# A change to a kernel

A Trainium2 kernel in raw Bass. Each change is traced through the code before it is run; then its result is given, and at the end why.

## The inputs

From the reference program:

~~~python
kernel_name = 'mk_audio_tower_d1_tok_audfeat256_r4_84e5c6'
~~~

The reference program's inputs, by name, type and shape:

~~~text
x: float32 [32, 256, 64]
L0_tok_w: float32 [64]
L0_tok_b: float32 [1]
L0_attn_Wq: float32 [64, 64]
L0_attn_bq: float32 [64]
L0_attn_Wk: float32 [64, 64]
L0_attn_bk: float32 [64]
L0_attn_Wv: float32 [64, 64]
L0_attn_bv: float32 [64]
L0_attn_Wo: float32 [64, 64]
L0_attn_bo: float32 [64]
L0_ffn_gamma: float32 [64]
L0_ffn_beta: float32 [64]
L0_ffn_Wr: float32 [64, 8]
L0_ffn_br: float32 [8]
L0_ffn_W1: float32 [8, 64, 128]
L0_ffn_b1: float32 [8, 128]
L0_ffn_W2: float32 [8, 128, 64]
L0_ffn_b2: float32 [8, 64]
~~~

## The kernel

This version passes the check below. Parts that the changes do not touch are left out, as marked.

~~~python
import concourse.bass as bass
from concourse import mybir
from concourse.alu_op_type import AluOpType as ALU
from contextlib import ExitStack
def audio_tower_kernel(
    nc: bass.Bass,
    x: bass.AP,
    tok_w: bass.AP,
    tok_b: bass.AP,
    Wq: bass.AP,
    bq: bass.AP,
    Wk: bass.AP,
# ... lines 13 to 26 left out
):
# ... lines 28 to 31 left out
    B, N, D = x.shape
    S = out.shape[1]
    P = 128
    T = N // P
    R = 2
    Q = S // R
    NE, HID = W1.shape[0], W1.shape[2]
    UB = 4
    UNITS = B // UB
    TU = UB * T
    C = 2 * S
    G = 4
    MB = 3
    VX = D + 2
    SCALE = float(D) ** -0.5
    EPS = 1e-5
    STAT = 6
    x_rows = x.rearrange("b (p t) d -> p b (t d)", t=T)
    out_rows = out.rearrange("b (p r) d -> p b (r d)", r=R)
    mixd = nc.dram_tensor("mixd", (UNITS, 2 * NE, C), fp32).ap()
    scored = nc.dram_tensor("scored", (UNITS, UB * N), fp32).ap()
    rdend = nc.dram_tensor("rdend", (UNITS, 2 * G, Q), fp32).ap()
    rstd2d = nc.dram_tensor("rstd2d", (UNITS, 2 * G, Q), fp32).ap()
    ctx = ExitStack()
    with ctx:
        def sb(name, shape, dt=fp32):
            return ctx.enter_context(nc.sbuf_tensor(name, shape, dt))
        def sem(name):
            return ctx.enter_context(nc.semaphore(name))
        ident = sb("ident", [P, P])
# ... lines 62 to 67 stand in the diff
        falling = sb("falling", [Q, NE])
        tok_col = sb("tok_col", [D, 2])
        wb_bc = sb("wb_bc", [P, D + 1])
        w_bc, b_col = wb_bc[:, 0:D], wb_bc[:, D:D + 1]
        bo_col = sb("bo_col", [P, 1])
# ... lines 73 to 88 left out
        gamma_col = sb("gamma_col", [P, 1])
        beta_col = sb("beta_col", [D, 1])
        wr_raw = sb("wr_raw", [P, NE])
        wr_bd = sb("wr_bd", [P, 2, NE])
        br_bc = sb("br_bc", [Q, NE])
# ... lines 94 to 99 stand in the diff
        w2_sb = sb("w2_sb", [HID, NE, D])
        b2_nat = sb("b2_nat", [NE, 2 * D])
        b2_col = sb("b2_col", [P, NE])
        X = sb("X", [P, B, T * D])
        xw = [sb(f"xw{i}", [P, TU, D]) for i in range(2)]
# ... lines 105 to 119 left out
        XZ = [sb(f"XZ{i}", [P, TU, D]) for i in range(2)]
# ... lines 121 to 123 left out
        pick = [sb(f"pick{i}", [P, TU, S]) for i in range(2)]
        H = sb("H", [P, UNITS, C])
        zT = [sb(f"zT{i}", [P, C]) for i in range(2)]
        qT = sb("qT", [P, 2, S])
        kT = sb("kT", [P, 2, S])
        v = [sb(f"v{i}", [Q, 2, R, 2, VX]) for i in range(2)]
        nmax = [sb(f"nmax{i}", [Q, 2 * R]) for i in range(2)]
        E = [sb(f"E{i}", [Q, 2, R, S]) for i in range(2)]
        den = [sb(f"den{i}", [Q, 2, 2, R]) for i in range(2)]
        rden = sb("rden", [Q, 2 * G])
        rden_q = sb("rden_q", [Q, 2 * G])
        rden_qk = sb("rden_qk", [Q, 2 * G])
        rdenT = sb("rdenT", [2 * G, Q])
        rdbc = sb("rdbc", [P, C])
        ET = [sb(f"ET{i}", [Q, 2, R * S]) for i in range(2)]
        OT = sb("OT", [P, C])
        attn = sb("attn", [P, C])
        sq2 = sb("sq2", [P, C])
        veps2 = sb("veps2", [Q, 2 * G])
        rstd2 = sb("rstd2", [Q, 2 * G])
        rstd2T = sb("rstd2T", [2 * G, Q])
        rbc2 = sb("rbc2", [P, C])
        uT = sb("uT", [P, UNITS, C])
        lg = sb("lg", [Q, 2 * G, NE])
        is1 = sb("is1", [Q, 2 * G, NE])
        pr1 = sb("pr1", [Q, 2 * G, NE])
        top2 = sb("top2", [Q, 2 * G])
        is2 = sb("is2", [Q, 2 * G, NE])
        pr2 = sb("pr2", [Q, 2 * G, NE])
        sel2 = sb("sel2", [Q, 2 * G, NE])
        gap = sb("gap", [Q, 2 * G])
        tanh = sb("tanh", [Q, 2 * G])
        lean = sb("lean", [Q, 2 * G, NE])
        mix = sb("mix", [Q, 2 * G, NE])
        mT = sb("mT", [2 * NE, C])
        mb = [sb(f"mb{i}", [P, NE, C]) for i in range(MB)]
        hid = [sb(f"hid{i}", [HID, 2, C]) for i in range(4)]
        ye = [sb(f"ye{i}", [P, C]) for i in range(4)]
        acc = [sb(f"acc{i}", [P, C]) for i in range(4)]
        warm = sb("warm", [HID, 1])
        y = [sb(f"y{i}", [Q, 2, 2, R, D]) for i in range(4)]
        PD = [ctx.enter_context(nc.psum_tensor(f"PD{i}", [P, 2, 512], fp32)) for i in range(4)]
        z_ps = hT_ps = OT_ps = PD[0][:, 0, 0:C]
        tie_ps = PD[0][:, 1, 0:3 * P]
        rank_ps = [PD[0][:, 1, 3 * P + TU * i:3 * P + TU * (i + 1)] for i in range(2)]
        qk_ps, ET_ps = PD[1][:, :, 0:2 * S], PD[1][0:Q, :, 0:R * S]
        S_ps, v_ps = [PD[1 + i][0:Q, :, 0:R * S] for i in range(2)], PD[2][0:Q, :, 0:2 * R * VX]
        scoreT_ps = PD[2][0:TU, 0, 0:P]
        bank2 = [u % 2 if u < UNITS - 2 else 1 for u in range(UNITS)]
        c2_ps = [PD[3][:, b, 0:C] for b in bank2]
        var2_ps = [PD[3][0:Q, b, C:C + 2 * G] for b in bank2]
        rstd2T_ps = [PD[3][0:2 * G, b, C:C + Q] for b in bank2]
        rdenT_ps = [PD[3][0:2 * G, (u + 1) % 2, C:C + Q] for u in range(UNITS - 1)] + [PD[0][0:2 * G, 0, C:C + Q]]
        hid_ps = [PD[2], PD[1]]
        y_ps = [PD[3][:, 0, 0:C], PD[0][:, 0, 0:C]]
        mT_ps = PD[0][0:2 * NE, 1, 0:C]
        back_ps = PD[3][0:Q, 1, :]
        last_ps = [PD[3][0:Q, 1, 0:2 * P], PD[2][0:Q, 0, 0:2 * P]]
        line0_ps = PD[1][:, :, :]
        wb_ps = PD[2][:, 1, 0:D + 1]
        def scratch(i):
            return PD[0][0:Q, 1, i * 64:(i + 1) * 64].rearrange("p (g e) -> p g e", e=NE)
        lg_ps, sel1_s, lg2_s, both_s, diff_s = (scratch(i) for i in range(5))
        top1_s, pm1_s, pm2_s = (PD[0][0:Q, 1, 320 + 8 * i:328 + 8 * i] for i in range(3))
        fall_s = PD[0][0:Q, 1, C:C + NE]
        wqT_ps, wkT_ps, woT_ps = PD[3][:, 0, 0:D], PD[3][:, 0, D:2 * D], PD[3][0:D, 0, 2 * D:3 * D]
# ... lines 190 to 197 stand in the diff
        pool_prep, pe_prep, act_prep, dve_prep = sem("pool_prep"), sem("pe_prep"), sem("act_prep"), sem("dve_prep")
        xw0_ok, line0_ok = sem("xw0_ok"), sem("line0_ok")
        xw_ok, sc_ok, scoreTp_ok, scoreT_ok, scored_ok = (
            sem("xw_ok"), sem("sc_ok"), sem("scoreTp_ok"), sem("scoreT_ok"), sem("scored_ok"))
        expneg_ok, gate_ok, xg_ok, cmp_ok, pick_ok = sem("expneg_ok"), sem("gate_ok"), sem("xg_ok"), sem("cmp_ok"), sem("pick_ok")
        srow_in = [sem(f"srow_in{i}") for i in range(2)]
        hTp_ok, hT_ok = sem("hTp_ok"), sem("hT_ok")
        stat_ok, spread_ok, inv_ok, xz_ok, zp_ok, z_ok = (
            sem("stat_ok"), sem("spread_ok"), sem("inv_ok"), sem("xz_ok"), sem("zp_ok"), sem("z_ok"))
        SPREAD = 8
        qkp_ok, vp_ok, q_ok, k_ok, v_ok = sem("qkp_ok"), sem("vp_ok"), sem("q_ok"), sem("k_ok"), sem("v_ok")
        S_ok, max_ok, exp_ok, ETp_ok, ET_ok, OTp_ok, OT_ok = (
            sem("S_ok"), sem("max_ok"), sem("exp_ok"), sem("ETp_ok"), sem("ET_ok"), sem("OTp_ok"), sem("OT_ok"))
        rd_step, rdenTp_ok, rdenT_ok, rdend_ok, rd_in, attn_ok, h1_ok = (
            sem("rd_step"), sem("rdenTp_ok"), sem("rdenT_ok"), sem("rdend_ok"), sem("rd_in"), sem("attn_ok"), sem("h1_ok"))
        c2p_ok, sq2_ok, var2p_ok, veps2_ok, rstd2_ok = sem("c2p_ok"), sem("sq2_ok"), sem("var2p_ok"), sem("veps2_ok"), sem("rstd2_ok")
        rstd2Tp_ok, rstd2T_ok, rstd2d_ok, rb2_in, u_ok = (
            sem("rstd2Tp_ok"), sem("rstd2T_ok"), sem("rstd2d_ok"), sem("rb2_in"), sem("u_ok"))
        lgp_ok, top, tanh_ok, mTp_ok, mT_ok, mixd_ok = (
            sem("lgp_ok"), sem("top"), sem("tanh_ok"), sem("mTp_ok"), sem("mT_ok"), sem("mixd_ok"))
        mb_in = [[sem(f"mb_in{i}_{h}") for h in range(2)] for i in range(MB)]
        TOP = 17
        hidp_ok, hid_ok, yp_ok, ye_ok, acc_ok = sem("hidp_ok"), sem("hid_ok"), sem("yp_ok"), sem("ye_ok"), sem("acc_ok")
        backp_ok, y_ok = sem("backp_ok"), sem("y_ok")
        stored = [sem(f"stored{i}") for i in range(4)]
        last_ok, last_y_ok = [sem(f"last_ok{i}") for i in range(2)], sem("last_y_ok")
# ... lines 224 to 229 left out
        def cols(pr, qt=0, n=1):
            c0 = pr * S + qt * Q
            return slice(c0, c0 + n * Q)
        halves = [slice(p * D, (p + 1) * D) for p in range(2)]
# ... lines 234 to 238 left out
        def read_mix(queue, n, half):
# ... lines 240 to 243 left out
            for i, p in enumerate(halves):
# ... lines 245 to 248 left out
        def _(sp):
# ... lines 250 to 252 left out
            for p in halves:
# ... lines 254 to 258 left out
            def write_scores(u):
                sp.wait_ge(scoreT_ok, u)
# ... lines 261 to 267 left out
            def spread(dst, line, done):
                for i, p in enumerate(halves):
                    sp.dma_start(dst[p, :], line[i * G:(i + 1) * G, :].rearrange("g q -> (g q)").partition_broadcast(D))\
                        .then_inc(done, 16)
            def write_den(u):
                sp.wait_ge(rdenT_ok, u + 1)
# ... lines 274 to 279 left out
            def write_std2(u):
                sp.wait_ge(rstd2T_ok, u + 1)
                sp.dma_start(rstd2d[u], rstd2T[:, :]).then_inc(rstd2d_ok, 16)
            def read_std2(u):
                sp.wait_ge(rstd2d_ok, 16 * (u + 1))
                if u >= 1:
                    sp.wait_ge(u_ok, u)
                spread(rbc2, rstd2d[u], rb2_in)
# ... lines 288 to 294 left out
            for p in halves:
# ... lines 296 to 300 left out
            for p in halves:
                sp.dma_start(wr_raw[p, :], Wr).then_inc(ffn_in, 16)
# ... lines 303 to 305 left out
            for p in halves:
                sp.dma_start(w1_raw[p, :, :], W1.rearrange("e d h -> d e h")).then_inc(w1_in, 16)
            for p in halves:
                sp.dma_start(gamma_col[p, :], gamma.unsqueeze(1)).then_inc(late_in, 16)
# ... lines 310 to 349 left out
            for pr, done in enumerate((y_ok, last_y_ok)):
# ... lines 351 to 357 left out
        def _(pool):
# ... lines 359 to 365 left out
            pool.iota(row_no[:, :], pattern=[[1, R], [R, Q]], base=0, channel_multiplier=0,
                      allow_small_or_imprecise_dtypes=True).then_inc(pool_prep, 1)
            pool.affine_select(out=ident[:, :], in_=ident[:, :], compare_op=ALU.not_equal, fill=1.0,
# ... lines 369 to 372 left out
            def weigh(u):
# ... lines 374 to 376 left out
                pool.tensor_tensor(xw[u % 2][:, :, :], X[:, tile(u), :].rearrange("p b (t d) -> p (b t) d", d=D),
                                   w_bc[:, None, :].to_broadcast([P, TU, D]), ALU.mult).then_inc(xw_ok, 1)
            def apply_gate(u):
# ... lines 380 to 384 left out
                pool.tensor_tensor(x_u, x_u, gate[u % 2][:, :, None].to_broadcast([P, TU, D]), ALU.mult).then_inc(xg_ok, 1)
            def inverse_std(u):
# ... lines 387 to 389 left out
                pool.tensor_tensor(inner[:, :], st[:, :, 2], st[:, :, 5], ALU.add).then_inc(spread_ok, 1)
                pool.wait_ge(spread_ok, done + 1)
                pool.tensor_tensor(apart2[:, :], apart[:, :], apart[:, :], ALU.mult).then_inc(spread_ok, 1)
                pool.wait_ge(gate_ok, 2 * u + 1)
                pool.tensor_tensor(plus2[:, :], one_plus[u % 2][:, :], one_plus[u % 2][:, :], ALU.mult).then_inc(spread_ok, 1)
                pool.wait_ge(spread_ok, done + 4)
                pool.tensor_scalar(eps_g[:, :], plus2[:, :], 4.0 * EPS, 1e30, ALU.mult, ALU.min).then_inc(spread_ok, 1)
                pool.wait_ge(spread_ok, done + 5)
                pool.tensor_tensor(outer[:, :], apart2[:, :], eps_g[:, :], ALU.add).then_inc(spread_ok, 1)
                pool.wait_ge(spread_ok, done + 6)
                pool.tensor_scalar(outer16[:, :], outer[:, :], 16.0, None, ALU.mult).then_inc(spread_ok, 1)
                pool.wait_ge(spread_ok, done + 7)
                pool.tensor_tensor(spread64[:, :], outer16[:, :], inner[:, :], ALU.add).then_inc(spread_ok, 1)
# ... lines 403 to 406 left out
            def normalise(u):
# ... lines 408 to 411 left out
                pool.tensor_tensor(XZ[u % 2][:, :, :], x_u, inv[:, :, None].to_broadcast([P, TU, D]), ALU.mult).then_inc(xz_ok, 1)
            def inverse_std2(u):
                pool.wait_ge(veps2_ok, u + 1)
                if u >= 1:
                    pool.wait_ge(rstd2Tp_ok, u)
                pool.tensor_tensor(rstd2[:, :], veps2[:, :], neg_half[0:Q, :], ALU.pow).then_inc(rstd2_ok, 1)
            def scale_out(u):
                pool.wait_ge(OT_ok, u + 1)
                pool.wait_ge(rd_in, 32 * (u + 1))
                if u >= 1:
                    pool.wait_ge(h1_ok, u)
                pool.tensor_tensor(attn[:, :], OT[:, :], rdbc[:, :], ALU.mult).then_inc(attn_ok, 1)
            def residual(u):
                pool.wait_ge(attn_ok, u + 1)
                pool.wait_ge(hT_ok, u + 1)
                pool.tensor_tensor(H[:, u, :], H[:, u, :], attn[:, :], ALU.add).then_inc(h1_ok, 1)
            def gather(k):
                n, e = divmod(k, NE)
                pool.wait_ge(ye_ok, k + 1)
                if e == 0:
                    pool.wait_ge(h1_ok, n + 1)
# ... lines 433 to 436 left out
                pool.tensor_tensor(acc[n % 4][:, :], H[:, n, :] if e == 0 else acc[n % 4][:, :], ye[k % 4][:, :], ALU.add)\
# ... lines 438 to 466 left out
            for i in range(4):
# ... lines 468 to 472 left out
                pool.tensor_tensor(acc[3][:, S:C], acc[3][:, S:C], ye[i][:, S:C], ALU.add).then_inc(last_ok[1], 1)
        @block.scalar
        def _(act):
# ... lines 476 to 480 left out
            def centre_weights():
                act.wait_ge(w_in, 48)
                for i, w in enumerate((wq_nat, wk_nat, wv_nat)):
                    if i >= 1:
                        act.wait_ge(flat_ok, i)
                    act.activation(flat[:, :], w[:, 0, :], ACT.Copy, scale=-1.0 / D,
                                   accum_out=neg_mean[:, i:i + 1]).then_inc(flat_ok, 1)
                for i, w in enumerate((wq_nat, wk_nat, wv_nat)):
                    act.wait_ge(flat_ok, i + 1)
                    act.activation(w_cen[i][:, :, :], w[:, :, :], ACT.Identity, bias=neg_mean[:, i:i + 1]).then_inc(cen_ok, 1)
            def prepare_attn():
                act.wait_ge(pe_prep, 1)
                act.wait_ge(dve_prep, 2)
                act.activation(woT[:, :], woT_ps, ACT.Copy).then_inc(act_prep, 1)
                for i, p in enumerate(halves):
                    act.activation(wq_bd[p, p], wqT_ps[p, :], ACT.Copy)
                    act.activation(wk_bd[p, p], wkT_ps[p, :], ACT.Copy)
                    act.activation(wv_bd[p, i, D:D + 1], wqT_ps[p, 0:1], ACT.Copy)
                    act.activation(wv_bd[p, i, D + 1:VX], wkT_ps[p, 0:1], ACT.Copy)
                act.wait_ge(pe_prep, 2)
                for i, p in enumerate(halves):
                    act.activation(wv_bd[p, i, 0:D], wv_ps[p, :], ACT.Copy)
                act.activation(vbias[:, 0:D], bv_ps, ACT.Copy).then_inc(act_prep, 1)
                act.activation(bq_col[:, :], bq_raw[:, :], ACT.Copy, scale=SCALE).then_inc(act_prep, 1)
# ... lines 505 to 511 stand in the diff
                    act.wait_ge(gate_ok, 2 * u)
                act.activation(expneg[:, :], score[u % 3][:, :], ACT.Exp, scale=-1.0).then_inc(expneg_ok, 1)
            def copy_scoreT(u):
                act.wait_ge(scoreTp_ok, u)
                if u >= 2:
                    act.wait_ge(scored_ok, 16 * (u - 1))
                act.activation(scoreT[:, :], scoreT_ps, ACT.Copy).then_inc(scoreT_ok, 1)
            def copy_denT(u):
                act.wait_ge(rdenTp_ok, u + 1)
                if u >= 1:
                    act.wait_ge(rdend_ok, 16 * u)
                act.activation(rdenT[:, :], rdenT_ps[u], ACT.Copy).then_inc(rdenT_ok, 1)
            def copy_std2T(u):
                act.wait_ge(rstd2Tp_ok, u + 1)
                if u >= 1:
                    act.wait_ge(rstd2d_ok, 16 * u)
                act.activation(rstd2T[:, :], rstd2T_ps[u], ACT.Copy).then_inc(rstd2T_ok, 1)
            def copy_hT(u):
                act.wait_ge(hTp_ok, u + 1)
                if u == 0:
                    act.wait_ge(bo_in, 32)
                act.activation(H[:, u, :], hT_ps, ACT.Identity, bias=bo_col[:, 0:1]).then_inc(hT_ok, 1)
            def copy_z(u):
                act.wait_ge(zp_ok, u + 1)
                if u >= 2:
                    act.wait_ge(vp_ok, u - 1)
                act.activation(zT[u % 2][:, :], z_ps, ACT.Copy, scale=float(D) ** 0.5).then_inc(z_ok, 1)
            def copy_q(u):
# ... lines 540 to 542 left out
                act.activation(qT[:, :, :], qk_ps[:, :, 0:S], ACT.Identity, bias=bq_col[:, 0:1], scale=SCALE).then_inc(q_ok, 1)
            def copy_k(u):
                act.activation(kT[:, :, :], qk_ps[:, :, S:2 * S], ACT.Identity, bias=bk_col[:, 0:1]).then_inc(k_ok, 1)
            def softmax(u, pr, ps=range(2)):
# ... lines 547 to 550 left out
                for p in ps:
                    act.wait_ge(max_ok, 4 * u + 2 * pr + p + 1)
                    for qt in range(R):
                        last = act.activation(E[pr][:, p, qt, :], S_ps[pr][:, p, qt * S:(qt + 1) * S], ACT.Exp,
                                              bias=nmax[pr][:, p * R + qt:p * R + qt + 1], scale=1.0,
                                              accum_out=den[u % 2][:, p, pr, qt:qt + 1])
                    if p == 1:
                        last.then_inc(exp_ok, 1)
            def copy_ET(u, pr):
# ... lines 560 to 562 left out
                act.activation(ET[pr][:, :, :], ET_ps, ACT.Copy).then_inc(ET_ok, 1)
            def copy_OT(u):
# ... lines 565 to 567 left out
                if u >= 1:
                    act.wait_ge(attn_ok, u)
                act.activation(OT[:, :], OT_ps, ACT.Copy).then_inc(OT_ok, 1)
            def squares2(u):
                act.wait_ge(c2p_ok, u + 1)
                if u >= 1:
                    act.wait_ge(var2p_ok, u)
                act.activation(sq2[:, :], c2_ps[u], ACT.Square, scale=((1.0 + EPS) / D) ** 0.5).then_inc(sq2_ok, 1)
            def gap_tanh(n):
                act.wait_ge(top, TOP * n + 13)
                act.activation(tanh[:, :], gap[:, :], ACT.Tanh, scale=0.5).then_inc(tanh_ok, 1)
            def copy_mT(n):
                act.wait_ge(mTp_ok, n + 1)
                if n >= 1:
                    act.wait_ge(mixd_ok, 16 * n)
                act.activation(mT[:, :], mT_ps, ACT.Copy, scale=0.5).then_inc(mT_ok, 1)
            def gelu(k):
# ... lines 585 to 588 left out
                act.activation(hid[k % 4][:, :, :], hid_ps[k % 2][:, :, 0:C], ACT.Gelu,
                               bias=b1_eff[:, e:e + 1]).then_inc(hid_ok, 1)
            def copy_y(n):
# ... lines 592 to 594 left out
                for pr in range(2):
                    last = act.activation(y[n % 4][:, pr, :, :, :].rearrange("q p r d -> q r p d"),
                                          back_ps.rearrange("q (a r p d) -> q a r p d", a=2, r=R, p=2)[:, pr],
                                          ACT.Copy)
                last.then_inc(y_ok, 1)
            def copy_last_y():
                act.wait_ge(backp_ok, UNITS)
                act.wait_ge(stored[3], 16 * (UNITS // 4 - 1))
                act.activation(y[3][:, 0, :, :, :].rearrange("q p r d -> q r p d"),
                               last_ps[0].rearrange("q (r p d) -> q r p d", r=R, p=2), ACT.Copy).then_inc(y_ok, 1)
# ... lines 605 to 610 left out
            for s in range(UNITS):
                if (u := unit(s, 1)) is not None:
                    copy_ET(u, 0)
                copy_z(s)
                if (u := unit(s, -2)) is not None:
                    copy_scoreT(u)
                if (u := unit(s, 3)) is not None:
# ... lines 618 to 623 stand in the diff
                    exp_neg(u)
                if (u := unit(s, -4)) is not None:
                    load_x(act, u)
                if (u := unit(s, 1)) is not None:
                    copy_denT(u)
# ... lines 629 to 683 left out
        def _(pe):
            def prepare_attn():
                pe.wait_ge(attn_in, 16 * N_ATTN)
                pe.wait_ge(cen_ok, 3)
                pe.transpose(wqT_ps, w_cen[0][:, :, :].rearrange("o c d -> o (c d)"), ident[0:D, 0:D])
                pe.transpose(wkT_ps, w_cen[1][:, :, :].rearrange("o c d -> o (c d)"), ident[0:D, 0:D])
                pe.transpose(woT_ps, wo_nat[:, :], ident[0:D, 0:D]).then_inc(pe_prep, 1)
                pe.wait_ge(act_prep, 1)
                pe.matmul(wv_ps, w_cen[2][:, :, :].rearrange("o c d -> o (c d)"), woT[:, :], start=True, stop=True)
                pe.matmul(bv_ps, bv_col[:, 0:1].to_broadcast([D, Q]), woT[:, :], start=True, stop=True)\
                    .then_inc(pe_prep, 1)
            def expert_bias(e0, e1):
                pe.wait_ge(rdenT_ok, 1)
                pe.wait_ge(ffn_in, 16 * N_FFN)
                pe.wait_ge(w1_in, 16 * N_W1)
                for e in range(e0, e1):
                    pe.matmul(w1b_ps[:, e:e + 1], w1_raw[0:D, e, :], beta_col[:, :], start=True, stop=True)
            def prepare_ffn():
# ... lines 702 to 707 stand in the diff
                    last = pe.transpose(line0_ps[:, g // 4, (g % 4) * P:(g % 4 + 1) * P],
                                        score[0][:, g:g + 1].to_broadcast([P, P]), ident[:, :])
                    if g % 4 == 3:
                        last.then_inc(line0_ok, 1)
            def turn_score(u):
                pe.wait_ge(sc_ok, 2 * u + 2)
                if u >= 2:
                    pe.wait_ge(scoreT_ok, u - 1)
                if u >= 3:
                    pe.wait_ge(exp_ok, 2 * (u - 2))
                pe.transpose(scoreT_ps, score[u % 3][:, :], ident[:, :]).then_inc(scoreTp_ok, 1)
            def select_z(u, pr):
# ... lines 720 to 725 left out
                for t in range(T):
                    for p in range(2):
                        g = (2 * pr + p) * T + t
                        last = pe.matmul(z_ps[halves[p], cols(pr, 0, R)], XZ[u % 2][:, g, :], pick[u % 2][:, g, :],
                                         start=(t == 0), stop=(t == T - 1))
                if pr == 1:
                    last.then_inc(zp_ok, 1)
            def select(u, pr):
                pe.wait_ge(xg_ok, u + 1)
                pe.wait_ge(z_ok, u + 1)
                for t in range(T):
                    for p in range(2):
                        b = 2 * pr + p
                        last = pe.matmul(hT_ps[halves[p], cols(pr, 0, R)], X[:, u * UB + b, t * D:(t + 1) * D],
                                         pick[u % 2][:, b * T + t, :], start=(t == 0), stop=(t == T - 1))
                if pr == 1:
                    last.then_inc(hTp_ok, 1)
# ... lines 743 to 749 stand in the diff
                pe.transpose(rstd2T_ps[u], rstd2[:, :], ident[0:Q, 0:Q]).then_inc(rstd2Tp_ok, 1)
            def project(u):
                pe.wait_ge(z_ok, u + 1)
                if u == 0:
                    pe.wait_ge(act_prep, 3)
                else:
                    pe.wait_ge(ET_ok, 2 * u)
                for i, w in enumerate((wq_bd, wk_bd)):
                    for pr in range(2):
                        for p in range(2):
                            last = pe.matmul(qk_ps[halves[p ^ pr], pr, i * S:(i + 1) * S], w[halves[p], halves[p]],
                                             zT[u % 2][halves[p], cols(pr, 0, R)], start=True, stop=True)
                last.then_inc(qkp_ok, 1)
            def values(u):
                pe.wait_ge(scoreT_ok, min(u + 2, UNITS - 1))
                if u >= 1:
                    pe.wait_ge(exp_ok, 2 * u)
                for pr in range(2):
                    for qt in range(R):
                        last = pe.matmul(v_ps[:, pr, qt * 2 * VX:(qt + 1) * 2 * VX], zT[u % 2][:, cols(pr, qt)],
                                         wv_bd[:, :, :].rearrange("p a c -> p (a c)"), start=True, stop=True)
                last.then_inc(vp_ok, 1)
            def scores(u, pr):
# ... lines 773 to 776 left out
                for qt in range(R):
                    for p in range(2):
                        last = pe.matmul(S_ps[pr][:, p, qt * S:(qt + 1) * S], qT[halves[p ^ pr], pr, qt * Q:(qt + 1) * Q],
                                         kT[halves[p ^ pr], pr, :], start=True, stop=True)
                last.then_inc(S_ok, 1)
            def turn_exp(u, pr):
                pe.wait_ge(exp_ok, 2 * u + pr + 1)
# ... lines 784 to 786 left out
                for p in range(2):
                    for kt in range(R):
                        for qt in range(R):
                            last = pe.transpose(ET_ps[:, p, kt * S + qt * Q:kt * S + (qt + 1) * Q],
                                                E[pr][:, p, qt, kt * Q:(kt + 1) * Q], ident[0:Q, 0:Q])
                last.then_inc(ETp_ok, 1)
            def attend(u, pr):
# ... lines 794 to 799 left out
                for kt in range(R):
                    for p in range(2):
                        last = pe.matmul(OT_ps[halves[p], cols(pr, 0, R)], v[u % 2][:, pr, kt, p, 0:D],
                                         ET[pr][:, p, kt * S:(kt + 1) * S], start=(kt == 0), stop=(kt == R - 1))
                last.then_inc(OTp_ok, 1)
            def centre2(u):
# ... lines 806 to 820 stand in the diff
                pe.wait_ge(u_ok, n + 1)
                if n == 0:
                    pe.wait_ge(dve_prep, 8)
                else:
                    pe.wait_ge(mT_ok, n)
                for g in range(G):
                    last = pe.matmul(lg_ps[:, 2 * g:2 * g + 2, :], uT[:, n, g * Q:(g + 1) * Q],
                                     wr_bd[:, :, :].rearrange("p a e -> p (a e)"), start=True, stop=True)
                last.then_inc(lgp_ok, 1)
            def turn_mix(n):
                pe.wait_ge(top, TOP * (n + 1))
                for g in range(G):
                    last = pe.transpose(mT_ps[:, g * Q:(g + 1) * Q],
                                        mix[:, 2 * g:2 * g + 2, :].rearrange("q a e -> q (a e)"), ident[0:Q, 0:Q])
                last.then_inc(mTp_ok, 1)
            def hidden(k):
                n, e = divmod(k, NE)
                if k == 0:
                    pe.wait_ge(act_prep, 4)
                    pe.wait_ge(w2_in, 16)
                    pe.wait_ge(exp_ok, 2 * UNITS)
                if k == 1:
                    pe.wait_ge(ET_ok, 2 * UNITS)
                if k >= 2:
                    pe.wait_ge(hid_ok, k - 1)
# ... lines 846 to 859 stand in the diff
                if k >= 2:
                    pe.wait_ge(ye_ok, k - 1)
                for p in range(2):
                    last = pe.matmul(y_ps[k % 2][halves[p], :], w2_sb[:, e, :], hid[k % 4][:, p, :], start=True, stop=True)
                last.then_inc(yp_ok, 1)
# ... lines 865 to 871 stand in the diff
                    last = pe.transpose(back_ps[:, g * P:(g + 1) * P], acc[n % 4][:, g * Q:(g + 1) * Q], ident[:, :])
                last.then_inc(backp_ok, 1)
            pe.wait_ge(pool_prep, 4)
            pe.wait_ge(tok_in, 32)
            pe.transpose(wb_ps[:, 0:D], tok_col[:, 0:1].to_broadcast([D, P]), ident[0:D, 0:D])
            pe.transpose(wb_ps[:, D:D + 1], tok_col[0:1, 1:2].to_broadcast([1, P]), ident[0:1, 0:1]).then_inc(wbp_ok, 1)
# ... lines 878 to 880 left out
            for s in range(UNITS):
# ... lines 882 to 884 left out
                select_z(s, 1)
                if (u := unit(s, -2)) is not None:
                    turn_score(u)
                if (u := unit(s, 3)) is not None:
# ... lines 889 to 894 stand in the diff
                if (u := unit(s, 1)) is not None:
                    turn_den(u)
                project(s)
                if (u := unit(s, 2)) is not None:
# ... lines 899 to 913 left out
                if s == 1:
                    expert_bias(4, 6)
                if (u := unit(s, 1)) is not None and s < UNITS - 1:
                    attend(u, 1)
# ... lines 918 to 923 stand in the diff
                    attend(s - 1, 1)
                turn_exp(s, 0)
            hidden(0)
            turn_exp(UNITS - 1, 1)
# ... lines 928 to 963 left out
            for pr in range(2):
                pe.wait_ge(last_ok[pr], 4)
                for r in range(R):
                    last = pe.transpose(last_ps[pr][:, r * P:(r + 1) * P], acc[3][:, cols(pr, r)], ident[:, :])
                last.then_inc(backp_ok, 1)
        @block.vector
        def _(dve):
            dve.memset(tie[:, :, :], -2e-38)
# ... lines 972 to 977 stand in the diff
            dve.memset(wr_bd[:, :, :], 0.0)
            dve.memset(neg_half[:, :], -0.5).then_inc(dve_prep, 1)
            def weigh0():
                dve.wait_ge(x_in[0], 32)
                dve.wait_ge(wb_ok, 1)
                dve.tensor_tensor(xw[0][:, :, :], X[:, tile(0), :].rearrange("p b (t d) -> p (b t) d", d=D),
                                  w_bc[:, None, :].to_broadcast([P, TU, D]), ALU.mult).then_inc(xw0_ok, 1)
            def score_sum(u):
# ... lines 986 to 990 left out
                dve.tensor_reduce(ssum[:, :], xw[u % 2][:, :, :], AX.X, ALU.add).then_inc(sc_ok, 1)
# ... lines 992 to 997 left out
                dve.tensor_tensor(score[u % 3][:, :], ssum[:, :], b_col.to_broadcast([P, TU]), ALU.add).then_inc(sc_ok, 1)
            def gate_value(u):
                dve.wait_ge(expneg_ok, u + 1)
                if u >= 2:
                    dve.wait_ge(spread_ok, SPREAD * (u - 1))
                dve.tensor_scalar(one_plus[u % 2][:, :], expneg[:, :], 1.0, None, ALU.add).then_inc(gate_ok, 1)
                dve.wait_ge(gate_ok, 2 * u + 1)
                if u >= 2:
                    dve.wait_ge(xg_ok, u - 1)
                dve.reciprocal(gate[u % 2][:, :], one_plus[u % 2][:, :]).then_inc(gate_ok, 1)
# ... lines 1008 to 1022 left out
            def one_hot(u, prs=(0, 1)):
# ... lines 1024 to 1027 left out
                dve.tensor_tensor(pick[u % 2][:, gs, :], row_no[:, None, :].to_broadcast([P, n, S]),
                                  rank_ps[u % 2][:, gs, None].to_broadcast([P, n, S]), ALU.is_equal)\
                    .then_inc(pick_ok, len(prs))
            def statistics(u):
# ... lines 1032 to 1034 left out
                for g in range(TU):
                    b, t = divmod(g, T)
                    last = dve.bn_stats(stat[u % 2][:, g, :], X[:, u * UB + b, t * D:(t + 1) * D])
                last.then_inc(stat_ok, 1)
            def copy_v(u):
# ... lines 1040 to 1043 left out
                for pr in range(2):
                    dve.tensor_tensor(v[u % 2][:, pr, :, :, :].rearrange("q r p c -> q (r p) c"),
                                      v_ps[:, pr, :].rearrange("q (g c) -> q g c", c=VX),
                                      vbias[:, None, :].to_broadcast([Q, 2 * R, VX]), ALU.add).then_inc(v_ok, 1)
            def row_max(u, pr):
                dve.wait_ge(S_ok, 2 * u + pr + 1)
                if u >= 1:
                    dve.wait_ge(exp_ok, 2 * (u - 1) + pr + 1)
                for p in range(2):
                    dve.tensor_reduce(nmax[pr][:, p * R:(p + 1) * R], S_ps[pr][:, p, :].rearrange("q (r s) -> q r s", r=R),
                                      AX.X, ALU.max, negate=True).then_inc(max_ok, 1)
            def one_over_den(u):
                vu = v[u % 2][:, :, :, :, :].rearrange("q a r p c -> q p (a r) c")
                by_p = [a[:, :].rearrange("q (p g) -> q p g", g=G) for a in (rden, rden_q, rden_qk)]
                dve.wait_ge(exp_ok, 2 * (u + 1))
# ... lines 1059 to 1061 left out
                dve.scalar_tensor_tensor(out=by_p[1], in0=vu[:, :, :, D], scalar=0.0, in1=by_p[0],
                                         op0=ALU.not_equal, op1=ALU.mult).then_inc(rd_step, 1)
                dve.wait_ge(rd_step, 3 * u + 2)
                if u >= 1:
                    dve.wait_ge(rdenTp_ok, u)
                dve.scalar_tensor_tensor(out=by_p[2], in0=vu[:, :, :, D + 1], scalar=0.0, in1=by_p[1],
                                         op0=ALU.not_equal, op1=ALU.mult).then_inc(rd_step, 1)
            def var_eps2(u):
                dve.wait_ge(var2p_ok, u + 1)
                if u >= 1:
                    dve.wait_ge(rstd2_ok, u)
# ... lines 1073 to 1086 stand in the diff
                dve.wait_ge(dve_prep, 6)
                dve.tensor_tensor(br_eff[:, :], wrb_ps, br_bc[:, :], ALU.add)
                dve.tensor_tensor(b1_eff[:, :], w1b_ps, b1_T[:, :], ALU.add).then_inc(dve_prep, 1)
            def copy_ET0(u):
                dve.wait_ge(ETp_ok, 2 * u + 1)
                dve.wait_ge(OTp_ok, 2 * (u - 1) + 1)
                dve.tensor_copy(ET[0][:, :, :], ET_ps).then_inc(ET_ok, 1)
            def bc(a):
                return a[:, :, None].to_broadcast([Q, 2 * G, NE])
            def route(n, part):
                done = TOP * n
                if part == 0:
                    dve.wait_ge(lgp_ok, n + 1)
                    dve.tensor_tensor(lg[:, :, :], lg_ps, br_eff[:, None, :].to_broadcast([Q, 2 * G, NE]), ALU.add)\
# ... lines 1101 to 1106 left out
                    dve.tensor_tensor(pr1[:, :, :], is1[:, :, :], fall_s[:, None, :].to_broadcast([Q, 2 * G, NE]), ALU.mult)\
                        .then_inc(top, 1)
                if part == 1:
# ... lines 1110 to 1114 left out
                    dve.scalar_tensor_tensor(out=lg2_s, in0=sel1_s, scalar=-3e38, in1=lg[:, :, :],
                                             op0=ALU.mult, op1=ALU.add).then_inc(top, 1)
                    dve.wait_ge(top, done + 7)
                    dve.tensor_reduce(top2[:, :], lg2_s, AX.X, ALU.max).then_inc(top, 1)
                if part == 2:
# ... lines 1120 to 1123 left out
                    dve.tensor_tensor(pr2[:, :, :], is2[:, :, :], fall_s[:, None, :].to_broadcast([Q, 2 * G, NE]), ALU.mult)\
# ... lines 1125 to 1129 left out
                if part == 3:
                    dve.wait_ge(top, done + 13)
                    dve.tensor_tensor(both_s, sel1_s, sel2[:, :, :], ALU.add).then_inc(top, 1)
# ... lines 1133 to 1135 left out
                    dve.tensor_tensor(lean[:, :, :], diff_s, bc(tanh[:, :]), ALU.mult).then_inc(top, 1)
# ... lines 1137 to 1139 left out
                    dve.tensor_tensor(mix[:, :, :], both_s, lean[:, :, :], ALU.add).then_inc(top, 1)
            def weighted(k):
# ... lines 1142 to 1147 left out
                dve.scalar_tensor_tensor(out=ye[k % 4][:, :], in0=y_ps[k % 2], scalar=b2_col[:, e:e + 1],
                                         in1=mb[n % MB][:, e, :], op0=ALU.add, op1=ALU.mult).then_inc(ye_ok, 1)
            dve.wait_ge(pool_prep, 2)
            dve.tensor_copy(tie_ps, tie[:, :, :].rearrange("p a b -> p (a b)")).then_inc(dve_prep, 1)
            dve.wait_ge(dve_prep, 2)
# ... lines 1153 to 1158 stand in the diff
            dve.tensor_tensor(center[:, :], ident[:, :], block_mean[:, :], ALU.subtract).then_inc(dve_prep, 1)
            dve.wait_ge(wbp_ok, 1)
            dve.tensor_copy(wb_bc[:, :], wb_ps).then_inc(wb_ok, 1)
# ... lines 1162 to 1169 stand in the diff
            score_sum(2)
            gate_value(1)
            statistics(1)
# ... lines 1173 to 1179 stand in the diff
                    one_over_den(u)
                if (u := unit(s, -1)) is not None:
                    compare(u, 0)
                    compare(u, 1)
                    one_hot(u)
# ... lines 1185 to 1196 left out
                row_max(s, 1)
                if (u := unit(s, -3)) is not None:
                    score_sum(u)
                if (u := unit(s, 2)) is not None:
                    var_eps2(u)
# ... lines 1202 to 1207 stand in the diff
            route(1, 1)
            route(1, 2)
            route(1, 3)
            for k in range(K):
# ... lines 1212 to 1225 left out
                if k >= K - 4:
# ... lines 1227 to 1232 left out
                    dve.tensor_tensor(acc[3][:, 0:S], acc[3][:, 0:S], ye[i][:, 0:S], ALU.add).then_inc(last_ok[0], 1)
            dve.wait_ge(backp_ok, UNITS + 1)
            dve.wait_ge(stored[3], 16 * (UNITS // 4 - 1))
            dve.tensor_copy(y[3][:, 1, :, :, :].rearrange("q p r d -> q r p d"),
                            last_ps[1].rearrange("q (r p d) -> q r p d", r=R, p=2)).then_inc(last_y_ok, 1)
# ... lines 1238 to 1257 left out
~~~

## The check

Each version is built for the chip and then run in the instruction-level simulator with its race detector on. The run must end, and the outputs must be finite and agree with the reference within bounds. A version can fail by a data race, a semaphore race, a deadlock, NaN or inf, wrong values, a read of memory that it has not written, or a refusal by the build. The simulator fills memory that was never written with NaN and refuses most reads of bytes that still belong to an earlier tile.

## Change 1, to the kernel above

~~~diff
--- before.py
+++ after.py
@@ -62,6 +62,7 @@
         block_mean = sb("block_mean", [P, P])
         center = sb("center", [P, P])
         ones2 = sb("ones2", [P, 2])
+        ones2_x = sb("ones2_x", [P, 2])
         tie = sb("tie", [P, 3, P])
         row_no = sb("row_no", [P, S])
         neg_half = sb("neg_half", [P, TU])
@@ -94,6 +95,8 @@
         br_eff = sb("br_eff", [Q, NE])
         w1_raw = sb("w1_raw", [P, NE, HID])
         w1_g = sb("w1_g", [P, NE, HID])
+        w1_c = w1_raw
+        wr_g = sb("wr_g", [P, NE])
         b1_nat = sb("b1_nat", [NE, HID])
         b1_T = sb("b1_T", [HID, NE])
         b1_eff = sb("b1_eff", [HID, NE])
@@ -190,8 +193,10 @@
         wv_ps, bv_ps = PD[3][:, 1, 0:D], PD[3][0:Q, 1, D:2 * D]
         w1b_ps, b1_ps, b2_ps, wrb_ps = (PD[3][:, 1, 2 * D + NE * i:2 * D + NE * (i + 1)] for i in range(4))
         wrb_ps = wrb_ps[0:Q]
+        wrc_ps, w1c_ps = PD[3][:, 1, 2 * D + 4 * NE:2 * D + 5 * NE], PD[2][:, :, :]
         x_in = [sem(f"x_in{i}") for i in range(UNITS)]
         tok_in, wbp_ok, wb_ok, w2_in = sem("tok_in"), sem("wbp_ok"), sem("wb_ok"), sem("w2_in")
+        w1g_ok, w1cp_ok, w1c_ok, wrg_ok, wr_ok = sem("w1g_ok"), sem("w1cp_ok"), sem("w1c_ok"), sem("wrg_ok"), sem("wr_ok")
         attn_in, ffn_in, w1_in, late_in = sem("attn_in"), sem("ffn_in"), sem("w1_in"), sem("late_in")
         w_in, bo_in, flat_ok, cen_ok = sem("w_in"), sem("bo_in"), sem("flat_ok"), sem("cen_ok")
         N_ATTN, N_FFN, N_W1, N_LATE = 8, 6, 2, 3
@@ -505,7 +510,12 @@
             def prepare_ffn():
                 act.wait_ge(w1_in, 16 * N_W1)
                 act.wait_ge(late_in, 16 * N_LATE)
-                act.activation(w1_g[:, :, :], w1_raw[:, :, :], ACT.Identity, scale=gamma_col[:, 0:1]).then_inc(act_prep, 1)
+                act.activation(w1_g[:, :, :], w1_raw[:, :, :], ACT.Identity, scale=gamma_col[:, 0:1]).then_inc(w1g_ok, 1)
+            def copy_centred():
+                act.wait_ge(w1cp_ok, 1)
+                act.wait_ge(pe_prep, 3)
+                act.activation(w1_c[:, :, :].rearrange("p e h -> p (e h)"), w1c_ps.rearrange("p b c -> p (b c)"), ACT.Copy)\
+                    .then_inc(act_prep, 1)
             def exp_neg(u):
                 act.wait_ge(sc_ok, 2 * u + 2)
                 if u >= 1:
@@ -618,6 +628,8 @@
                     copy_std2T(u)
                 if (u := unit(s, 1)) is not None:
                     copy_ET(u, 1)
+                if s == 2:
+                    copy_centred()
                 if s >= 1:
                     copy_hT(s)
                 if (u := unit(s, -2)) is not None:
@@ -702,6 +714,21 @@
                 pe.matmul(wrb_ps, beta_col[:, 0:1].to_broadcast([D, Q]), wr_raw[0:D, :], start=True, stop=True)
                 pe.transpose(b1_ps, b1_nat[:, :], ident[0:NE, 0:NE])
                 pe.transpose(b2_ps, b2_nat[:, :], ident[0:NE, 0:NE]).then_inc(pe_prep, 1)
+            def centre_experts():
+                pe.wait_ge(w1g_ok, 1)
+                pe.wait_ge(exp_ok, 4)
+                pe.wait_ge(scoreT_ok, 4)
+                rows = w1_g[:, :, :].rearrange("p e h -> p (e h)")
+                for bank in range(2):
+                    for i, p in enumerate(halves):
+                        last = pe.matmul(w1c_ps[halves[i ^ bank], bank, :], center[p, p],
+                                         rows[p, bank * 512:(bank + 1) * 512], start=True, stop=True)
+                last.then_inc(w1cp_ok, 1)
+            def centre_router():
+                pe.wait_ge(wrg_ok, 1)
+                for p in halves:
+                    last = pe.matmul(wrc_ps[p, :], center[p, p], wr_g[p, :], start=True, stop=True)
+                last.then_inc(pe_prep, 1)
             def spread_score0():
                 pe.wait_ge(sc_ok, 2)
                 for g in range(TU):
@@ -743,7 +770,7 @@
             def turn_den(u):
                 pe.wait_ge(rd_step, 3 * (u + 1))
                 if 3 <= u < UNITS - 1:
-                    pe.wait_ge(u_ok, u - 2)
+                    pe.wait_ge(rstd2T_ok, u - 2)
                 pe.transpose(rdenT_ps[u], rden_qk[:, :], ident[0:Q, 0:Q]).then_inc(rdenTp_ok, 1)
             def turn_std2(u):
                 pe.wait_ge(rstd2_ok, u + 1)
@@ -806,15 +833,21 @@
                 pe.wait_ge(h1_ok, u + 1)
                 if u <= 1:
                     pe.wait_ge(dve_prep, 7)
+                    pe.wait_ge(wr_ok, 1)
                 else:
-                    pe.wait_ge(u_ok, u - 1 if u < UNITS - 2 else u)
+                    pe.wait_ge(rstd2T_ok, u - 1 if u < UNITS - 2 else u)
                 if u + 1 < UNITS - 1:
                     pe.wait_ge(rdenT_ok, u + 2)
-                pe.matmul(c2_ps[u], center[:, :], H[:, u, :], start=True, stop=True).then_inc(c2p_ok, 1)
+                for pr in range(2):
+                    for p in range(2):
+                        last = pe.matmul(c2_ps[u][halves[p ^ pr], cols(pr, 0, R)], center[halves[p], halves[p]],
+                                         H[halves[p], u, cols(pr, 0, R)], start=True, stop=True)
+                last.then_inc(c2p_ok, 1)
             def variance2(u):
                 pe.wait_ge(sq2_ok, u + 1)
                 for g in range(G):
-                    last = pe.matmul(var2_ps[u].rearrange("q (p g) -> q p g", g=G)[:, :, g], sq2[:, g * Q:(g + 1) * Q], ones2[:, :],
+                    last = pe.matmul(var2_ps[u].rearrange("q (p g) -> q p g", g=G)[:, :, g], sq2[:, g * Q:(g + 1) * Q],
+                                     (ones2 if g < R else ones2_x)[:, :],
                                      start=True, stop=True)
                 last.then_inc(var2p_ok, 1)
             def logits(n):
@@ -846,14 +879,14 @@
                 if k % NE == 0:
                     pe.wait_ge(u_ok, n + 1)
                 for p in range(2):
-                    last = pe.matmul(hid_ps[k % 2][:, p, 0:C], w1_g[halves[p], e, :], uT[halves[p], n, :],
+                    last = pe.matmul(hid_ps[k % 2][:, p, 0:C], w1_c[halves[p], e, :], uT[halves[p], n, :],
                                      start=True, stop=True)
                 last.then_inc(hidp_ok, 1)
             def second(k):
                 e = k % NE
                 pe.wait_ge(hid_ok, k + 1)
                 if k == 0:
-                    pe.wait_ge(u_ok, UNITS - 3)
+                    pe.wait_ge(rstd2T_ok, UNITS - 3)
                 if k == 1:
                     pe.wait_ge(OT_ok, UNITS)
                     pe.wait_ge(rdenT_ok, UNITS)
@@ -865,7 +898,7 @@
             def turn_back(n):
                 pe.wait_ge(acc_ok, NE * (n + 1))
                 if n == 0:
-                    pe.wait_ge(u_ok, UNITS)
+                    pe.wait_ge(rstd2T_ok, UNITS)
                 else:
                     pe.wait_ge(y_ok, n)
                 for g in range(G):
@@ -889,6 +922,8 @@
                     turn_std2(u)
                 if (u := unit(s, 1)) is not None:
                     turn_exp(u, 1)
+                if s == 2:
+                    centre_experts()
                 if s >= 1:
                     select(s, 0)
                     select(s, 1)
@@ -918,6 +953,7 @@
                 if s == 1:
                     expert_bias(6, NE)
                     prepare_ffn()
+                    centre_router()
                 if (u := unit(s, 2)) is not None:
                     variance2(u)
                 if s == UNITS - 1:
@@ -972,6 +1008,7 @@
             dve.memset(ident[:, :], 0.0).then_inc(dve_prep, 1)
             dve.memset(block_mean[:, :], 0.0)
             dve.memset(ones2[:, :], 0.0)
+            dve.memset(ones2_x[:, :], 0.0)
             dve.memset(wq_bd[:, :], 0.0)
             dve.memset(wk_bd[:, :], 0.0)
             dve.memset(wv_bd[:, :, :], 0.0)
@@ -1073,14 +1110,18 @@
                 dve.tensor_scalar(veps2[:, :], var2_ps[u], EPS * EPS, None, ALU.add).then_inc(veps2_ok, 1)
             def normalise2(u):
                 dve.wait_ge(rb2_in, 32 * (u + 1))
-                dve.tensor_tensor(uT[:, u, :], c2_ps[u], rbc2[:, :], ALU.mult).then_inc(u_ok, 1)
+                dve.wait_ge(h1_ok, u + 1)
+                dve.tensor_tensor(uT[:, u, :], H[:, u, :], rbc2[:, :], ALU.mult).then_inc(u_ok, 1)
             def prepare_router():
                 dve.wait_ge(ffn_in, 16 * N_FFN)
                 dve.wait_ge(late_in, 16 * N_LATE)
+                dve.tensor_scalar(wr_g[:, :], wr_raw[:, :], gamma_col[:, 0:1], None, ALU.mult).then_inc(wrg_ok, 1)
+            def copy_router():
                 for i, p in enumerate(halves):
-                    dve.tensor_scalar(wr_bd[p, i, :], wr_raw[p, :], gamma_col[p, 0:1], None, ALU.mult)
+                    last = dve.tensor_copy(wr_bd[p, i, :], wrc_ps[p, :])
+                last.then_inc(wr_ok, 1)
             def prepare_ffn():
-                dve.wait_ge(pe_prep, 3)
+                dve.wait_ge(pe_prep, 4)
                 dve.wait_ge(late_in, 16 * N_LATE)
                 dve.tensor_copy(b1_T[:, :], b1_ps).then_inc(dve_prep, 1)
                 dve.tensor_copy(b2_col[:, :], b2_ps)
@@ -1153,6 +1194,8 @@
             dve.memset(block_mean[halves[0], halves[0]], 1.0 / D)
             dve.memset(block_mean[halves[1], halves[1]], 1.0 / D)
             dve.memset(ones2[halves[0], 0:1], 1.0)
+            dve.memset(ones2_x[halves[0], 1:2], 1.0)
+            dve.memset(ones2_x[halves[1], 0:1], 1.0)
             dve.memset(ones2[halves[1], 1:2], 1.0).then_inc(dve_prep, 1)
             dve.wait_ge(pool_prep, 4)
             dve.wait_ge(dve_prep, 4)
@@ -1162,8 +1205,8 @@
             weigh0()
             score_sum(0)
             statistics(0)
+            gate_value(0)
             score_sum(1)
-            gate_value(0)
             for pr in range(2):
                 compare(0, pr)
                 one_hot(0, [pr])
@@ -1173,7 +1216,7 @@
             for s in range(UNITS):
                 if s == 2:
                     prepare_ffn()
-                    prepare_router()
+                    copy_router()
                 if s == UNITS - 1:
                     route(0, 0)
                 if (u := unit(s, 1)) is not None:
@@ -1202,6 +1245,8 @@
                 if (u := unit(s, -2)) is not None:
                     gate_value(u)
                     statistics(u)
+                if s == 1:
+                    prepare_router()
             copy_ET0(UNITS - 1)
             route(1, 0)
             one_over_den(UNITS - 1)
~~~

### Trace

1. Hunks in order.
- `ones2_x` [P,2] is added, with memsets. `w1_c = w1_raw` is a second name for the same bytes. `wr_g` [P,NE] is added.
- `wrc_ps` is PD[3] bank 1, columns 2D+4NE to 2D+5NE. `w1c_ps` is all of PD[2]. There are five new semaphores.
- ACT `prepare_ffn` now increments `w1g_ok`. `copy_centred` (s == 2) writes `w1_c` and gives `act_prep`.
- PE gains `centre_experts` (s == 2) and `centre_router` (s == 1).
- `turn_den`, `centre2`, `second` and `turn_back` wait on `rstd2T_ok` instead of `u_ok`. `centre2` becomes four half matmuls, and `variance2` picks `ones2` or `ones2_x`. `hidden` reads `w1_c`.
- DVE: `normalise2` reads H; `prepare_router` writes `wr_g`; `copy_router` fills `wr_bd`; `prepare_ffn` waits `pe_prep` 4; `gate_value(0)` moves before `score_sum(1)`.

2. Algebra. Formerly uT = (center·H)·rstd and the weights were gamma·W. Now uT = H·rstd and the weights are center·(gamma·W). Each block of `center` is I − 1/D, which is symmetric, and the per-column rstd commutes with it. The biases `w1b_ps` and `wrb_ps` come from beta and the raw weights, so they are unchanged. Values agree up to fp32 rounding.

3. Are the swapped halves put right? `centre2` writes `c2_ps[u][halves[p ^ pr], ...]`, so for pr=1 partitions 0-63 hold p=1. Groups g=2,3 are pr=1, and they take `ones2_x`, where half 0 has column 1 and half 1 has column 0. Column p therefore still sums p. `w1c_ps[halves[i ^ bank], bank, :]` swaps halves in bank 1, but both halves of `w1_raw` are loaded from the same W1 and both halves of `gamma_col` from the same gamma, so the two results are equal.

4. Is `w1_raw` overwritten while it is still read? Its readers are ACT's `w1_g` activation and PE's `expert_bias`. `copy_centred` waits `w1cp_ok` 1 (after `w1g_ok`) and `pe_prep` 3. `prepare_attn` gives 2 and `prepare_ffn` the third, issued after `expert_bias(6, NE)`. The Trainium skill's tensor-engine page states that matmuls complete in program order, so 3 covers every bias matmul. The alias is safe.

5. Counts. `act_prep`: woT, vbias and bq_col give 3, `copy_centred` gives 4; `hidden(0)` waits 4. `pe_prep`: `centre_router` gives 4, and DVE `prepare_ffn` waits 4. `wr_bd` is written before `wr_ok`; `centre2(0)` waits `wr_ok` 1 on PE, so later `logits` is covered.

6. Does `centre_router` block? PE at s=1 waits `wrg_ok`, which DVE gives at the end of s=1. Before that DVE needs `S_ok` for `scores(1,1)`, `expneg_ok` 4 and pool results. ACT's `exp_neg(3)` needs `score_sum(3)`, from DVE's trip 0. The printed PE lines after `centre_router` in that trip are `variance2` (none yet) and `turn_exp(1,0)`; neither feeds `row_max(1,1)`. The `scores` calls lie in lines left out, ahead of it by elimination. No cycle shows.

7. `centre_experts` overwrites PD[2]. Who still reads it? `S_ps[1]` of unit 1 ends with `exp_ok` 4, and its `v_ps` was overwritten by those scores. `scoreT_ps` (bank 0): `turn_score(4)` comes just before in trip 2, and `scoreT_ok` 4 means its copy is done. ACT runs `copy_scoreT(4)` and `copy_ET(1,1)` ahead of `copy_centred`, so neither wait forms a cycle. `w1g_ok` needs ACT's `prepare_ffn` call before trip 2's `copy_centred`; that call is left out.

8. Does the next PD[2] writer wait for `copy_centred`? `values(2)` waits `scoreT_ok` 4 and `exp_ok` 4, neither of which covers it; `project(2)` waits `ET_ok` 4, also given before it. The remaining candidate is `centre2(0)`, under `unit(s, 2)` directly after `project(s)`: it waits `rdenT_ok` 2. ACT issues `copy_denT(1)` after `copy_centred`, and the Trainium skill's PSUM page calls ScalarE a strict FIFO, so that value implies the read is over. The place of `values(s)` is left out; the printed branch sits directly after `project(s)`, which points to `centre2` first.

9. `rstd2T_ok` for `u_ok`. DVE no longer reads `c2_ps`; the last access of unit u's bank is `copy_std2T(u)`, after squares, variance and transpose.
- `turn_den(3)` writes bank 0 and waits 1: unit 0 is done.
- `centre2(2)` waits 1: unit 0, same bank. In the tail, `centre2(UNITS-2)` waits UNITS−2, so unit UNITS−3 is done; `centre2(UNITS-1)` waits UNITS−1, so UNITS−2 is done.
- `second(0)` waits UNITS−3, so UNITS−4 and earlier are done, all units on bank 0 when UNITS is even. `turn_back(0)` waits UNITS. These close.

10. `normalise2` reads H after `h1_ok` u+1. `residual` is the last write of `H[:, u, :]`; `gather` only reads it. `rbc2` reuse still waits `u_ok`. Both SBUF inputs start at partition 0.

11. `wrc_ps` shares bank 1 with `rdenT_ps[0]`; `expert_bias` waited `rdenT_ok` 1. While DVE copies it in trip 2, PE's `turn_den(1)` and `centre2(0)` use bank 0. `turn_den(2)` reaches bank 1 only after `centre2(0)` has waited `wr_ok`.

12. Row tiles. In `centre2`, half 1 of one bank is written by rows 64-127 (pr=0, p=1) and next by rows 0-63 (pr=1, p=0). The PSUM page says different row tiles in one bank × quadrant may collide. `project` and `centre_experts` give each bank and half one row tile; `centre2` does not. The matmuls are one engine's stream in order, write disjoint columns, and the two that start together target different halves; only the tail of the second meets the third. Whether the detector treats that as a conflict is not settled by the code. It stays a risk.

13. Operands. `copy_centred` reads 1024 fp32 over two banks; the skill allows a multi-bank read. Each 512-column matmul fits one bank. `ones2_x` is zeroed before the `dve_prep` 2 wait, filled, and read after `dve_prep` 7. `gate_value(0)` earlier needs only `sc_ok` 2 for `exp_neg(0)`. The two new tensors hold 40 bytes of data per partition.

14. Weighing. No certain fault was found. The riskiest new access is `w1c_ps` in PD[2] before `values(2)`, closed by `centre2(0)`'s `pe.wait_ge(rdenT_ok, u + 2)` if it is issued first. Remaining doubts are the row tiles in `centre2` and the unseen ACT call of `prepare_ffn`. The forecast is a pass.

Verdict before the run: it passes the check (chance of passing: 75 in 100).

### Result

The version failed with a data race.

~~~text
PsumBankConflict: PSUM bank conflict (core 0): PE WRITE(PD3) and the earlier PE WRITE(PD3) both use PSUM bank 6, partitions 64-95, and nothing orders them: the earlier instruction is PE instruction #176 and engine PE is only synchronized with PE instructions through #166. PSUM collision: two Tensor Engine matmuls from different row tiles (stationary operands at SBUF partitions 64 and 0, tiling mode 64x64) write the same PSUM bank quadrant (partitions 64-127 and 64-127) without ordering. The PE array runs different row tiles of one tiling mode concurrently; on trn2 this is NRT error 1004 (PSUM_COLLISION) at 4 or more fp32 columns per matmul and silently wrong sums at 1-2 columns.
Prior Instruction I-1746 :  PE Matmult out=[dt.float32@PD3_set+65536:[[1024, 64], [1, 204]]] in=[dt.float32@H_set+208896:[[3264, 64], [1, 204]], dt.float32@center_set+8256:[[128, 64], [1, 64]]] start_tensor_calc=True stop_tensor_calc=True tile_size=(64, 64) tile_position=(64, 64) 
Current Instruction I-1747 :  PE Matmult out=[dt.float32@PD3_set+65740:[[1024, 64], [1, 204]]] in=[dt.float32@H_set+204:[[3264, 64], [1, 204]], dt.float32@center_set:[[128, 64], [1, 64]]] start_tensor_calc=True stop_tensor_calc=True tile_size=(64, 64) tile_position=(0, 64) 
~~~

## Trying a fix

Step 12 found it, in `centre2(0)`: I-1746 is pr=0, p=1 (rows 64, column 0 of `H`), I-1747 is pr=1, p=0 (rows 0, columns from 204). `halves[p ^ pr]` must become `halves[p]`, one row tile per quadrant, and `variance2` then takes `ones2` throughout.

~~~diff
--- before.py
+++ after.py
@@ -839,8 +839,7 @@
                 if u + 1 < UNITS - 1:
                     pe.wait_ge(rdenT_ok, u + 2)
-                for pr in range(2):
-                    for p in range(2):
-                        last = pe.matmul(c2_ps[u][halves[p ^ pr], cols(pr, 0, R)], center[halves[p], halves[p]],
-                                         H[halves[p], u, cols(pr, 0, R)], start=True, stop=True)
+                for p in range(2):
+                    last = pe.matmul(c2_ps[u][halves[p], :], center[halves[p], halves[p]],
+                                     H[halves[p], u, :], start=True, stop=True)
                 last.then_inc(c2p_ok, 1)
             def variance2(u):
@@ -848,5 +847,5 @@
                 for g in range(G):
                     last = pe.matmul(var2_ps[u].rearrange("q (p g) -> q p g", g=G)[:, :, g], sq2[:, g * Q:(g + 1) * Q],
-                                     (ones2 if g < R else ones2_x)[:, :],
+                                     ones2[:, :],
                                      start=True, stop=True)
                 last.then_inc(var2p_ok, 1)
~~~

Rows 0-63 now write only partitions 0-63 of the bank and rows 64-127 only 64-127, so no quadrant sees two row tiles. Each matmul has 408 columns, within one bank, and `c2p_ok` still rises once per unit. `ones2_x` stays filled but unread. The first fault stopped the run at unit 0, so the later `rstd2T_ok` waits and the reuse of PD[2] before `values(2)` are untested; by count they hold. Chance of passing: 80 in 100.

The patched version passed the check.

The pass confirms that one row tile per bank and half is enough in `centre2`; the patched version was not run on a chip. It cures the fault and adds no wait. It gives up the swapped halves in `centre2` and keeps the rest of the change. The word "must" above is too strong: a wait between the two writes, or the earlier full-height matmul, would also remove the conflict. The tensor `ones2_x` and its three memsets are left without a reader and could be removed. No run tested the `rstd2T_ok` waits alone. The reuse of PD[2] does not hold "by count" alone: it also needs `centre2(0)` to be issued before `values(2)`, and the place of that call is in lines left out. The passing run reported no conflict there.

## Why change 1 failed

The rule is in the message and in the Trainium skill's PSUM page: two row tiles of one tiling mode must not write one bank × quadrant unsynchronised, at disjoint columns or not. The page measured error 1004 at 4 or more columns, so that error is to be expected on a chip here. The earlier kernel was protected by its single full-height `center[:, :]` matmul, which had no second row tile.

The trace in hindsight. Step 12 reached the exact pair and then let it go. It wrote that different row tiles "may collide" and that "only the tail of the second meets the third", and it called the outcome "not settled by the code".

The page that it cited settles it: the collision is by bank × quadrant, not by column. Nothing confines the overlap to a tail either, since the message states that the array runs different row tiles of one tiling mode concurrently. Nor are the second and third matmuls the only such pair: the fourth (pr=1, p=1, rows 64-127) writes the half that the first (pr=0, p=0, rows 0-63) writes. In-order issue on one engine does not keep row tiles apart. The contrast that step 12 itself drew, that `project` and `centre_experts` give each bank and half one row tile and `centre2` does not, was the finding. The patched version restores that property in `centre2`. Step 14's other doubt, the unseen ACT call of `prepare_ffn`, is not what the message reports.

To carry over. When a full-height matmul is split into row tiles, list for each bank × quadrant which row tiles write it; two of the same tiling mode with no wait or explicit drain to order them are a conflict even at disjoint columns and on one engine's queue.
